# A change to a kernel

A Trainium2 kernel in raw Bass. Each change is traced through the code before it is run; then its result is given, and at the end why.

## The inputs

From the reference program:

~~~python
kernel_name = 'mk_prb_d1_jaxref_r8_0222c1'
~~~

The reference program's inputs, by name, type and shape:

~~~text
L0_attn_q_input: float32 [4, 512, 256]
L0_attn_Wq: float32 [256, 256]
L0_attn_bq: float32 [256]
L0_attn_Wk: float32 [16, 256]
L0_attn_bk: float32 [16]
L0_attn_Wv: float32 [16, 256]
L0_attn_bv: float32 [16]
L0_attn_Wo: float32 [256, 256]
L0_attn_bo: float32 [256]
L0_ffn_w_router: float32 [256, 32]
L0_ffn_corr_bias: float32 [32]
L0_ffn_gate_w: float32 [32, 256, 176]
L0_ffn_up_w: float32 [32, 256, 176]
L0_ffn_down_w: float32 [32, 176, 256]
L0_ffn_sh_gate_w: float32 [256, 352]
L0_ffn_sh_up_w: float32 [256, 352]
L0_ffn_sh_down_w: float32 [352, 256]
~~~

## The kernel

This version passes the check below. Parts that the changes do not touch are left out, as marked.

~~~python
from contextlib import ExitStack
import numpy as np
import concourse.bass as bass
from concourse import mybir
F32 = mybir.dt.float32
BF16 = mybir.dt.bfloat16
F16 = mybir.dt.float16
U32 = mybir.dt.uint32
I32 = mybir.dt.int32
ALU = mybir.AluOpType
ACT = mybir.ActivationFunctionType
AX = mybir.AxisListType.X
P = 128
B, T, D = 4, 512, 256
NTOK = B * T
NT = NTOK // P
IT = T // P
KC = D // P
NH, HD = 16, 16
E, M = 32, 176
# ... lines 21 to 28 stand in the diff
ROW = D + E
HUGE = 3e38
BIG = 1e30
EPS = 1e-5
SCALE = 0.25
ST_GROUP = 4
class Stream:
    def __init__(self, sem):
        self.sem, self.count, self.ops, self.seen = sem, 0, [], {}
    def __call__(self, op, after=(), signal=True):
        waits = []
        for token in after:
            if token is None:
                continue
            sem, value = token
            if self.seen.get(id(sem), 0) < value:
                self.seen[id(sem)] = value
                waits.append((sem, value))
        if signal:
            self.count += 1
        self.ops.append((waits, op, (self.sem, 1) if signal else None))
        return (self.sem, self.count) if signal else None
    def dma(self, op, sem, after=()):
        self(op, after, signal=False)
        sem[1] += 16
        self.ops[-1] = (self.ops[-1][0], op, (sem[0], 16))
        return (sem[0], sem[1])
    def wait(self, after):
        self(None, after, signal=False)
    def play(self, eng):
        for waits, op, inc in self.ops:
            for sem, value in waits:
                eng.wait_ge(sem, value)
            if op is not None:
# ... lines 63 to 70 stand in the diff
            return ctx.enter_context(nc.sbuf_tensor(name, shape, dt))
        def dsem(name):
            return [ctx.enter_context(nc.semaphore(name)), 0]
        weights = sb("weights", [P, E * WCOL])
        top = [EARLY * WCOL]
        def carve(shape, dt=F32, parts=P):
            n = int(np.prod(shape))
            words = (n * mybir.dt.size(dt) + 31) // 32 * 8
            v = weights[0:parts, top[0]:top[0] + words]
            top[0] += words
            if dt != F32:
                v = v.bitcast(dt)
            v = v[:, 0:n]
            names = "abcd"[:len(shape)]
            if len(shape) > 1:
                v = v.rearrange(f"p ({' '.join(names)}) -> p {' '.join(names)}",
                                **dict(zip(names, shape)))
# ... lines 88 to 115 stand in the diff
        var = carve([NT])
        scores = carve([NT, E])
        sfc = carve([NT, E + 2])
        pairs = carve([2, NT, G])
        gsum = carve([NT, G + 4])
        top8 = carve([NT, 8])
        gsel = carve([NT, G + 4])
        masked = carve([NT, E + 2])
        picked = carve([NT, E + 2])
        sel = carve([NT, E])
        selb = carve([NT, E], BF16)
        comb = carve([NT, E])
# ... lines 128 to 130 left out
        ends = carve([E])
        offs = carve([E])
        pos = carve([NT, E])
        pos8 = carve([NT, 8])
# ... lines 135 to 153 stand in the diff
        mrow = carve([3, P])
        mpart = carve([2, 3, P], BF16)
        lrec = carve([2, IT, ST_GROUP])
        xin = carve([NT, D])
        xin_flat = xin.rearrange("p t d -> p (t d)")
        pexp = [xin_flat[:, i * 2 * T:(i + 1) * 2 * T].rearrange("p (a b) -> p a b", a=2) for i in range(4)]
        NXN = 8
# ... lines 161 to 172 stand in the diff
            v = xflat[:, slot_at[0]:slot_at[0] + n]
            slot_at[0] += n
            return v
        NXG = 8
        xg = [slot_view(ROW) for _ in range(NXG)]
        xgT = [slot_view(D).rearrange("p (a b) -> p a b", a=KC) for _ in range(2)]
        sg = [slot_view(M) for _ in range(2)]
        hh = [slot_view(M) for _ in range(2)]
        hT = [slot_view(2 * P).rearrange("p (a b) -> p a b", a=2) for _ in range(2)]
        NY = 6
        ys = [attT[:, 0, D * i:D * i + D] for i in range(NY)]
        assert slot_at[0] <= KC * NTOK
        bank = ctx.enter_context(nc.psum_tensor("bank", [P, 8, 512], F32))
        rows_d = nc.dram_tensor("rows_d", [NTOK, ROW], F32).ap()
        q_d = nc.dram_tensor("q_d", [B, 3, D, T], BF16).ap()
        k_d = nc.dram_tensor("k_d", [B, 3, HD, T], BF16).ap()
# ... lines 189 to 204 stand in the diff
        huge = [pool(lambda e, v=v: e.memset(v, HUGE)) for v in (sfc, masked, gsum)][-1]
        zero = dve(lambda e: e.memset(zero_sb, 0.0))
        free = [None] * 8
        xnT_ready, xn_read, row_out = [], [None] * NXN, [None] * 4
        row_s = [dsem(f"row_s{i}") for i in range(4)]
        rstd_ready = [None] * (NT // 2)
        def statistics(g):
            for t in (2 * g, 2 * g + 1):
                st = dve(lambda e, t=t: e.bn_stats(stats[:, t, :], xin[:, t, :]), [x_in[g]])
                ag = dve(lambda e, t=t: e.bn_aggr(mv[:, t, :], stats[:, t, :]), [st])
            ve = pool(lambda e: e.tensor_scalar(rstd[:, 2 * g:2 * g + 2], mv[:, 2 * g:2 * g + 2, 1], EPS, None,
                                                ALU.add), [ag])
            rstd_ready[g] = pool(lambda e: e.tensor_tensor(rstd[:, 2 * g:2 * g + 2], rstd[:, 2 * g:2 * g + 2],
                                                           var[:, 2 * g:2 * g + 2], ALU.pow), [ve, power])
        def normalize(g):
            for t in (2 * g, 2 * g + 1):
                s = t % NXN
                nm = dve(lambda e, t=t, s=s: e.tensor_scalar(xn[:, s, :], xin[:, t, :], mv[:, t, 0:1],
                                                             rstd[:, t:t + 1], ALU.subtract, ALU.mult),
                         [rstd_ready[g], xn_read[s], row_out[g % 4]])
# ... lines 225 to 232 stand in the diff
                    bank[:, b, 0:D].rearrange("p (a b) -> p a b", a=KC)), [tr])
                xnT_ready.append(free[b])
            s = 2 * g % NXN
            row_out[g % 4] = act.dma(lambda e: e.dma_start(
# ... lines 237 to 247 stand in the diff
        proj_unit = [0]
        def project(b, c, q):
            rows = P if c < KC else HD
            for k in range(KC):
# ... lines 252 to 270 stand in the diff
            wrote_qk[b].append(parts_free[i])
        def stack(b):
            for r in range(6):
                sp.dma(lambda e, r=r: e.dma_start(
                    qs[b % 2][16 * r:16 * r + 16, :, :],
                    q_d[b, QP[r]].rearrange("(d h) t -> d h t", h=NH)), stk_s[b % 4],
                    wrote_qk[b] + [st_read[b - 2] if b >= 2 else None])
                stacked[b] = sp.dma(lambda e, r=r: e.dma_start(
                    ks[b % 2][16 * r:16 * r + 16, :], k_d[b, KP[r]]), stk_s[b % 4])
        values_ready, scored = [None] * 2, [None] * 2
        def values_and_logits(h):
            b = 6 + h
            for t in range(8 * h, 8 * h + 8):
# ... lines 284 to 290 stand in the diff
                v_sb[:, 8 * h:8 * h + 8, 0:HD], vr[:, :, 0:HD],
                bv_sb.unsqueeze(1).to_broadcast([P, 8, HD]), ALU.add), [mm, vones])
            free[b] = scored[h] = act(lambda e, h=h, vr=vr: e.activation(
                scores[:, 8 * h:8 * h + 8, :], vr[:, :, HD:HD + E], ACT.Sigmoid), [mm, values_ready[h]])
        tok = {}
        grp = sfc[:, :, 0:E].rearrange("p t (g k) -> p t g k", k=GE)
        def route_groups():
            cb_b = cb_sb.unsqueeze(1).to_broadcast([P, NT, E])
            prev = dve(lambda e: e.tensor_tensor(sfc[:, :, 0:E], scores, cb_b, ALU.add), scored + [huge])
            for n, (a, c) in enumerate(((0, 1), (0, 2), (0, 3), (1, 2), (1, 3), (2, 3))):
                dst = gsum[:, :, 0:G] if n == 0 else pairs[:, 0]
# ... lines 302 to 321 left out
        comb_s = dsem("comb_s")
# ... lines 323 to 329 left out
        def route_ranks():
# ... lines 331 to 333 left out
            for t in range(NT - 1):
                n = NT - 1 - t
                rk = pe(lambda e, t=t, n=n: e.matmul(
                    bank[:, 4, (t + 1) * E:].rearrange("p (t e) -> p t e", e=E), mask_sb[:, 4, :],
                    selb[:, t, :].unsqueeze(1).to_broadcast([P, n, E]), start=False, stop=True,
                    skip_group_check=True), signal=(n == 1))
            tot = pe(lambda e: e.matmul(bank[:, 5, :], mask_sb[:, 4, :], selb2, start=True, stop=True), [free[5]])
            c1 = free[5] = dve(lambda e: e.tensor_reduce(
                cnt, bank[:, 5, :].rearrange("p (t e) -> p e t", e=E), AX, ALU.add), [tot])
            tok["rank"] = free[4] = dve(lambda e: e.tensor_copy(
# ... lines 344 to 350 stand in the diff
                     [tok["ntile"]])
            c5 = dve(lambda e: e.tensor_reduce(offs, cmp_a, AX, ALU.add), [c4])
            c6 = tok["ends"] = dve(lambda e: e.tensor_tensor(ends, offs, ntile, ALU.add), [c5])
            tok["offs"] = dve(lambda e: e.tensor_scalar(offs, offs, float(P), 1.0, ALU.mult, ALU.add), [c6])
        def route_places():
            p1 = dve(lambda e: e.tensor_tensor(pos, pos, offs.unsqueeze(1).to_broadcast([P, NT, E]), ALU.add),
                     [tok["rank"], tok["offs"]])
            p2 = dve(lambda e: e.tensor_tensor(pos, pos, sel, ALU.mult), [p1])
            for t in range(NT):
                p3 = dve(lambda e, t=t: e.max(pos8[:, t, :], pos[:, t, :]), [p2])
            k6 = slice(0, TOPK)
            p4 = dve(lambda e: e.tensor_scalar(posu[:, :, k6], pos8[:, :, k6], -1.0, None, ALU.add), [p3])
            p5 = dve(lambda e: e.tensor_scalar(hiu[:, :, k6], posu[:, :, k6], 7, None, ALU.logical_shift_right), [p4])
            p6 = dve(lambda e: e.tensor_scalar(lou[:, :, k6], posu[:, :, k6], P - 1, None, ALU.bitwise_and), [p4])
            dve(lambda e: e.tensor_copy(hi[:, :, k6], hiu[:, :, k6]), [p5])
            tok["places"] = dve(lambda e: e.tensor_copy(lo[:, :, k6], lou[:, :, k6]), [p6])
        def route_experts():
# ... lines 368 to 389 stand in the diff
                                                start=(q == 0), stop=(q == NOH - 1)),
                        [tok["slot_marks"], tok["row_marks"], free[7]], signal=(q == NOH - 1))
            oh_read[0] = mm
            if b == 0:
                free[7] = dve(lambda e: e.tensor_copy(table, bank[:, 7, 0:P]), [mm])
            else:
                free[7] = dve(lambda e: e.tensor_tensor(table, bank[:, 7, 0:P], table, ALU.add), [mm, tok["table"]])
            tok["table"] = free[7]
        S_BANKS, O_BANK, X_BANK = (4, 5), 6, 7
        unit = [0]
        red = [None] * B
        def max_units(b):
# ... lines 402 to 406 left out
            def run(i, h0, nh):
# ... lines 408 to 410 left out
                for h in range(h0, h0 + nh):
# ... lines 412 to 415 left out
                    mm = pe(lambda e, o=o: e.matmul(
                        bank[:, sbk, o + w - P:o + w], mask_sb[:, 0, :], mask_sb[:, 1, :],
                        start=False, stop=True, skip_group_check=True), [masks_ready], signal=(h == h0 + nh - 1))
                red[b] = free[sbk] = dve(lambda e: e.tensor_reduce(
                    mx[:, b % 2, h0:h0 + nh, i],
                    bank[:, sbk, 0:nh * w].rearrange("p (h s) -> p h s", h=nh), AX, ALU.max),
                    [mm, max_read[b % 2]])
            return [lambda a=a: run(*a) for a in units]
        max_s = [dsem(f"max_s{i}") for i in range(2)]
        max_read, mpart_free, max_in = [None, None], [None, None], [None] * B
        def max_rows(b):
            i = b % 2
# ... lines 428 to 434 stand in the diff
            r1 = dve(lambda e: e.tensor_tensor(mrow[0:n, 1, :], mrow[0:n, 0, :], mpart[0:n, i, 0, :], ALU.subtract), [h1])
            m1 = dve(lambda e: e.tensor_copy(mpart[0:n, i, 1, :], mrow[0:n, 1, :]), [r1])
            l1 = dve(lambda e: e.tensor_tensor(mpart[0:n, i, 2, :], mrow[0:n, 1, :], mpart[0:n, i, 1, :], ALU.subtract), [m1])
            for j in range(3):
                mpart_free[i] = max_in[b] = sp.dma(lambda e, j=j: e.dma_start(
                    qs[i][96 + j:97 + j, :, :].rearrange("p h (i t) -> p (h i) t", t=P),
                    mpart[0:n, i, j, :]), max_s[i], [l1])
# ... lines 442 to 446 left out
        attT_ready = [None] * B
        def attend(b, between):
            i2 = b % 2
            def scores_of(g, j, pair):
                c0, w = j * P, T - j * P
                s2 = su[0] % 2
# ... lines 453 to 455 left out
                for k in range(2):
# ... lines 457 to 461 left out
                    mm = pe(lambda e, sbk=sbk: e.matmul(
# ... lines 463 to 470 left out
            places = 3 * len(steps) - 9
            at = [0, 0]
# ... lines 473 to 494 left out
            heads_out(b, *turned)
            for half in range(2):
                xb = 6 + half
                for i in range(2 * half, 2 * half + 2):
# ... lines 499 to 505 stand in the diff
            att_free[0] = tr
            attT_ready[b] = free[7]
        att_done = [None]
        def value(b, g, j, made):
            c0, w = j * P, T - j * P
            for k in range(ST_GROUP):
                px, ex = made[k // 2]
                mm = pe(lambda e, k=k, px=px: e.matmul(
                    bank[32 * k:32 * k + 32, O_BANK, c0:T], v_sb[:, b * IT + j, :],
                    pexp[px][:, k % 2, 0:w], start=(j == 0), stop=True, skip_group_check=True),
                    [ex, values_ready[1], free[O_BANK]], signal=(k == ST_GROUP - 1))
            for px, _ in made:
                p_free[px] = mm
            if j < IT - 1:
                return None
            s = g % 2
            free[O_BANK] = act(lambda e: e.copy(o_sb[:, s, :], bank[:, O_BANK, :]), [mm, o_free[s]])
            return g, free[O_BANK]
        def heads_out(b, g, copied):
# ... lines 525 to 531 stand in the diff
            d1 = dve(lambda e: e.tensor_scalar(lrec[:, s], o4[:, :, :, HD], 1.0 / BIG, None, ALU.max), [tr])
            d2 = dve(lambda e: e.reciprocal(lrec[:, s], lrec[:, s]), [d1])
            att_done[0] = free[X_BANK] = dve(lambda e: e.tensor_tensor(
                att[:, :, g * 64:g * 64 + 64].rearrange("p i (h c) -> p i h c", h=ST_GROUP),
                o4[:, :, :, 0:HD], lrec[:, s].unsqueeze(3).to_broadcast([P, IT, ST_GROUP, HD]), ALU.mult),
                [d2, att_free[0]])
        def pieces(*calls):
# ... lines 539 to 551 stand in the diff
                out.append(f)
                upto = len(b) * (i + 1) // len(a)
                out += b[j:upto]
                j = upto
            return out
        statistics(0)
        for g in range(2):
            statistics(g + 1)
            normalize(g)
        for c in range(KC + 1):
# ... lines 562 to 568 stand in the diff
            normalize(g)
        for f in merged(max_units(0), pieces(*[(project, 1, c, 6 + c % 2) for c in range(KC + 1)], (stack, 1),
                                             (values_and_logits, 0), (values_and_logits, 1),
# ... lines 572 to 575 left out
        route_top(gsum, gsel, "gsum", 0)
        LEAD = 4
        extra = {
# ... lines 579 to 588 stand in the diff
                between = extra[b][:LEAD] + merged(max_units(b + 1), extra[b][LEAD:]) + pieces((max_rows, b + 1))
            else:
                between = extra[b]
            attend(b, between)
            if b + 2 < B:
                stack(b + 2)
        table_ready, rows_full, experts = tok["table"], tok["rows_full"], tok["experts"]
        acc_init = tok["acc_init"]
        t1 = dve(lambda e: e.tensor_scalar(gidx[:, :], table, -1.0, 0.0, ALU.add, ALU.max), [table_ready])
        t2 = dve(lambda e: e.tensor_scalar(tabm[:, 0], table, 0.0, col_sb[:, 1:2], ALU.is_equal, ALU.mult), [t1])
        t3 = dve(lambda e: e.tensor_scalar(tabm[:, 1], table, -1.0, None, ALU.add), [t2])
# ... lines 600 to 665 stand in the diff
        def slot_a(i):
            s, s2 = i % NXG, i % 2
# ... lines 668 to 676 stand in the diff
            gb = 2 + s2
            expert_of(pe, i, "pe")
            for k in range(KC):
                mm = pe(lambda e, k=k, i=i: e.matmul(
                    bank[:, gb, 0:2 * M], xgT[s2][:, k, :],
                    wflat[:, bass.ds(regs["pe", i] * WCOL + k * 2 * M, 2 * M)],
                    start=(k == 0), stop=(k == KC - 1)), [cp, free[gb]] + loaded + [experts], signal=(k == KC - 1))
            xT_free[s2] = mm
            sa = act(lambda e: e.activation(sg[s2], bank[:, gb, 0:M], ACT.Silu), [mm, sg_free[s2]])
            hm = dve(lambda e: e.tensor_tensor(hh[s2], sg[s2], bank[:, gb, M:2 * M], ALU.mult), [sa, hh_free[s2]])
            sg_free[s2] = free[gb] = hm
            return hm
        def slot_c(i, hm):
            s2 = i % 2
# ... lines 691 to 697 stand in the diff
                     [tr, hT_free[s2]])
            free[hb] = cp
            return cp
        def slot_d(i, cp):
            s, s2, y = i % NXG, i % 2, i % NY
            yb = 6 + s2
            for k in range(2):
                mm = pe(lambda e, k=k, i=i: e.matmul(
                    bank[:, yb, 0:D], hT[s2][0:MC, k, :],
                    wflat[0:MC, bass.ds(regs["pe", i] * WCOL + GU + k * D, D)],
                    start=(k == 0), stop=(k == 1)), [cp, free[yb]], signal=(k == 1))
            hT_free[s2] = mm
# ... lines 710 to 716 stand in the diff
            y_free[y] = pool.dma(lambda e, i=i: e.indirect_dma_start(
                out=acc_d[a][:, :], out_offset=bass.IndirectOffsetOnAxis(ap=sidx[:, i:i + 1], axis=0),
                in_=ys[y], in_offset=None, compute_op=ALU.add), y_s[y], [yw] + added[a])
            added[a] = [y_free[y]]
        A, Bq, Cq = {}, {}, {}
        for i in range(NSLOT + 3):
            if i + AHEAD < NSLOT:
                gather(i + AHEAD)
# ... lines 725 to 732 left out
        f_s = [dsem(f"f_s{i}") for i in range(4)]
        o_s = [dsem(f"o_s{i}") for i in range(4)]
        done = []
        last_mm = [(pe.sem, pe.count)]
        for c in range(4):
            fin = [weights[:, (2 * c + a) * 4 * D:(2 * c + a + 1) * 4 * D].rearrange("p (t d) -> p t d", d=D)
                   for a in range(2)]
            rows = slice(c * 4 * P, (c + 1) * 4 * P)
# ... lines 741 to 743 left out
            ad = dve(lambda e, f=fin: e.tensor_tensor(f[0], f[0], f[1], ALU.add), [ld])
            done.append(sp.dma(lambda e, f=fin, r=rows: e.dma_start(
                out[r, :].rearrange("(t p) d -> p t d", p=P), f[0]), o_s[c], [ad]))
        sp.wait(done)
        block = ctx.enter_context(nc.Block())
        block.sync(sp.play)
        block.scalar(act.play)
        block.vector(dve.play)
        block.gpsimd(pool.play)
# ... lines 753 to 758 stand in the diff
    masks = np.ones((P, 5, P), np.float32)
    masks[:, 0] = np.eye(P)
    masks[:, 1] = np.where(p[None, :] < p[:, None], 0.0, -BIG)
    masks[:, 2] = masks[:, 1].T
    masks[:, 3] = p[:, None] < p[None, :]
    jc = np.broadcast_to(np.arange(NT, dtype=np.float32) * P, (P, E, NT))
    ltri = np.broadcast_to((np.arange(E)[None, :] < np.arange(E)[:, None]).astype(np.float32), (P, E, E))
    col = np.zeros((P, 4), np.float32)
    col[:, 0] = p
    col[:, 1] = NTOK + 1 + p
    iota = np.broadcast_to(p.astype(np.float16), (P, P))
    return dict(ident=ident, masks=masks, jc=jc, ltri=ltri, col=col, iota=iota)
def kernel(**inputs):
    import concourse.bacc as bacc
    from concourse.bass_utils import run_bass_kernel_spmd
# ... lines 774 to 793 stand in the diff
            for k, v in arrays.items()]
    y = nc.dram_tensor("out_y", (NTOK, D), F32, kind="ExternalOutput").ap()
    build(nc, *args, y)
    r = run_bass_kernel_spmd(nc, [arrays], core_ids=[0])
    return r.results[0]["out_y"].reshape(B, T, D)
~~~

## The check

Each version is built for the chip and then run in the instruction-level simulator with its race detector on. The run must end, and the outputs must be finite and agree with the reference within bounds. A version can fail by a data race, a semaphore race, a deadlock, NaN or inf, wrong values, a read of memory that it has not written, or a refusal by the build. The simulator fills memory that was never written with NaN and refuses most reads of bytes that still belong to an earlier tile.

## Change 1, to the kernel above

~~~diff
--- before.py
+++ after.py
@@ -21,8 +21,11 @@
 MC = M // 2
 G, GE = 8, 4
 TOPK, TOPG = 6, 4
-EARLY = 3
-LATE2 = 28
+EARLY = 4
+MID = EARLY + 4
+PIECES = 6
+NPB = 3
+NHB, NOB = 5, 9
 WCOL = KC * 2 * M + 2 * D
 GU = KC * 2 * M
 NSLOT = (NTOK * TOPK) // P + E - 1
@@ -63,8 +66,7 @@
                 ins = op(eng)
                 if inc:
                     ins.then_inc(*inc)
-def build(nc, x, wq, wk, wvr, wo, bq, bk, bv, bo, cb, wts, sgu, sdn,
-          ident, masks, jc, ltri, col, iota, out):
+def build(nc, x, first, proj, tables, iota, shared, sdn, wts, out):
     ctx = ExitStack()
     with ctx:
         def sb(name, shape, dt=F32):
@@ -88,28 +90,26 @@
             return v
         xnT = sb("xnT", [P, KC, NTOK])
         attT = sb("attT", [P, KC, NTOK])
-        sgu_sb = sb("sgu_sb", [P, KC, 4 * M])
+        def parted(whole, shapes):
+            at, views = 0, []
+            for shape in shapes:
+                n = int(np.prod(shape))
+                v = whole[:, at:at + n]
+                views.append(v.rearrange("p (a b) -> p a b", b=shape[-1]) if len(shape) > 1 else v)
+                at += n
+            assert at == whole.shape[1]
+            return views
+        first_sb = sb("first_sb", [P, P + 4])
+        id_sb, col_sb = parted(first_sb, ((P,), (4,)))
+        shared_sb = sb("shared_sb", [P, D + KC * D + KC * 4 * M])
+        bo_sb, wo_sb, sgu_sb = parted(shared_sb, ((D,), (KC, D), (KC, 4 * M)))
         sdn_sb = sb("sdn_sb", [MC, 4, D])
-        id_sb = sb("id_sb", [P, P])
-        bo_sb = sb("bo_sb", [P, D])
-        wo_sb = sb("wo_sb", [P, KC, D])
-        col_sb = sb("col_sb", [P, 4])
+        sh_act = sb("sh_act", [MC, 2, T])
         gidx = sb("gidx", [P, P], U32)
         sidx = sb("sidx", [P, P], U32)
         erow = sb("erow", [1, P], I32)
-        wq_sb = carve([KC, D])
-        wk_sb = carve([KC, HD])
-        wvr_sb = carve([KC, HD + E])
-        bq_sb = carve([2])
-        bk_sb = carve([1])
-        bv_sb = carve([HD])
-        cb_sb = carve([E])
-        mask_sb = carve([5, P], BF16)
-        jc_sb = carve([E, NT])
-        ltri_sb = carve([E, E])
-        iota_sb = carve([P], F16)
-        zero_sb = carve([D])
-        masks32 = carve([5, P])
+        tables_sb = carve([E * NT + E * E + 5 * P])
+        jc_sb, ltri_sb, masks32 = parted(tables_sb, ((E, NT), (E, E), (5, P)))
         stats = carve([NT, 6])
         mv = carve([NT, 2])
         rstd = carve([NT])
@@ -135,19 +135,25 @@
         posu = carve([NT, 8], U32)
         hiu = carve([NT, 8], U32)
         lou = carve([NT, 8], U32)
-        hi = carve([NT, 8])
-        lo = carve([NT, 8])
         ecmp = carve([E])
         ecol = carve([2])
+        assert top[0] >= MID * WCOL
+        mask_sb = carve([5, P], BF16)
+        iota_sb = carve([P], F16)
+        zero_sb = carve([D])
+        proj_sb = carve([KC * D + KC * HD + KC * (HD + E) + KC + 1 + HD + E])
+        wq_sb, wk_sb, wvr_sb, bq_sb, bk_sb, bv_sb, cb_sb = parted(
+            proj_sb, ((KC, D), (KC, HD), (KC, HD + E), (KC,), (1,), (HD,), (E,)))
         table = carve([P])
         tokid = carve([NT])
         tabm = carve([2, P])
+        hi = carve([NT, 8])
+        lo = carve([NT, 8])
         NOH = IT * TOPK
         oh = carve([NOH, 2, P], F16)
         v_sb = carve([NT, 2 * HD])
-        q32 = carve([2, T])
-        r32 = carve([2, T])
-        parts_sb = carve([2, 3, T], BF16)
+        q32 = carve([NPB, T])
+        parts_sb = carve([NPB, 3, T], BF16)
         qs = [carve([NH, T], BF16) for _ in range(2)]
         ks = [carve([T], BF16) for _ in range(2)]
         mx = carve([2, NH, IT])
@@ -161,12 +167,13 @@
         xn = carve([NXN, D])
         o_sb = xn[:, 0:4, :].rearrange("p (a b) d -> p a (b d)", a=2)
         att = xn[:, 4:8, :]
-        assert top[0] <= E * WCOL, (top[0] - E * WCOL)
-        top[0] = LATE2 * WCOL
-        sh_act = carve([2, T])
-        sh_h = carve([4, T])
-        ores = carve([2, D])
-        assert top[0] <= E * WCOL
+        assert top[0] <= E * WCOL, top[0] - E * WCOL
+        top[0] = EARLY * WCOL
+        hidden = [carve([T]) for _ in range(NHB)]
+        ores = [carve([D]) for _ in range(NOB)]
+        assert top[0] <= MID * WCOL
+        last_hidden = [attT[:, 1, 0:T], attT[:, 1, T:2 * T], attT[:, 1, 2 * T:3 * T], attT[:, 0, 0:T]]
+        last_ores = [attT[:, 0, T + i * D:T + (i + 1) * D] for i in range(IT)]
         slot_at = [0]
         xflat = xnT[:, :, :].rearrange("p a b -> p (a b)")
         def slot_view(n):
@@ -189,16 +196,15 @@
         acc_d = [nc.dram_tensor(f"acc_d{i}", [NTOK + P, D], F32).ap() for i in range(2)]
         sems = {n: ctx.enter_context(nc.semaphore(n)) for n in ("pe_s", "act_s", "dve_s", "pool_s", "sp_s")}
         pe, act, dve, pool, sp = (Stream(sems[n]) for n in ("pe_s", "act_s", "dve_s", "pool_s", "sp_s"))
-        const_s, const2_s = dsem("const_s"), dsem("const2_s")
-        x_s = [dsem(f"x_s{i}") for i in range(8)]
-        x_v = x.rearrange("(g t p) d -> g p t d", t=2, p=P)
-        x_in = [sp.dma(lambda e, g=g: e.dma_start(xin[:, 2 * g:2 * g + 2, :], x_v[g]), x_s[g]) for g in range(8)]
-        for dst, src in ((id_sb[:, :], ident), (wq_sb, wq), (bq_sb, bq), (wk_sb, wk), (bk_sb[0:HD, :], bk),
-                         (wvr_sb, wvr), (bv_sb, bv), (cb_sb, cb), (col_sb[:, :], col)):
-            consts = act.dma(lambda e, d=dst, s=src: e.dma_start(d, s), const_s)
-        for dst, src in ((masks32, masks), (jc_sb, jc), (ltri_sb, ltri), (iota_sb, iota),
-                         (bo_sb[:, :], bo), (wo_sb[:, :, :], wo), (sgu_sb[:, :, :], sgu), (sdn_sb[:, :, :], sdn)):
-            consts2 = act.dma(lambda e, d=dst, s=src: e.dma_start(d, s), const2_s)
+        x_v = x.rearrange("(t p) d -> p t d", p=P)
+        x_in = [None] * (NT // 2)
+        for n, (t0, t1) in enumerate(((0, 2), (2, 4), (4, 8), (8, 12), (12, 16))):
+            landed = sp.dma(lambda e, t0=t0, t1=t1: e.dma_start(xin[:, t0:t1, :], x_v[:, t0:t1, :]), dsem(f"x_s{n}"))
+            x_in[t0 // 2:t1 // 2] = [landed] * ((t1 - t0) // 2)
+        first_in, proj_in, tables_in, iota_in, shared_in, sdn_in = [
+            act.dma(lambda e, d=dst, s=src: e.dma_start(d, s), dsem(f"const_s{n}"))
+            for n, (dst, src) in enumerate(((first_sb[:, :], first), (proj_sb, proj), (tables_sb, tables),
+                                            (iota_sb, iota), (shared_sb[:, :], shared), (sdn_sb[:, :, :], sdn)))]
         power = pool(lambda e: e.memset(var, -0.5))
         vones = pool(lambda e: e.memset(v_sb, 1.0))
         kones = [dve(lambda e, i=i: e.memset(ks[i][96:128, :], 1.0)) for i in range(2)]
@@ -225,8 +231,8 @@
                 b = t % 4
                 for k in range(KC):
                     tr = pe(lambda e, s=s, k=k, b=b: e.transpose(bank[:, b, k * P:(k + 1) * P],
-                                                                 xn[:, s, k * P:(k + 1) * P], id_sb[:, :]),
-                            [nm, consts, free[b]], signal=(k == KC - 1))
+                                                                 xn[:, s, k * P:(k + 1) * P], id_sb),
+                            [nm, first_in, free[b]], signal=(k == KC - 1))
                 xn_read[s] = tr
                 free[b] = act(lambda e, t=t, b=b: e.copy(
                     xnT[:, :, t * P:(t + 1) * P],
@@ -237,11 +243,11 @@
                 rows_d[2 * g * P:(2 * g + 2) * P, 0:D].rearrange("(t p) d -> p t d", p=P),
                 xn[:, s:s + 2, :]), row_s[g % 4], [nm])
         init_s = dsem("init_s")
-        w_s = [dsem(f"w_s{i}") for i in range(3)]
-        qk_s = [dsem(f"qk_s{i}") for i in range(2)]
+        w_s = dsem("w_early_s")
+        qk_s = [dsem(f"qk_s{i}") for i in range(NPB)]
         stk_s = [dsem(f"stk_s{i}") for i in range(4)]
         stacked = [None] * B
-        parts_free = [None, None]
+        parts_free, q32_free = [None] * NPB, [None] * NPB
         QP, KP = (0, 0, 1, 1, 0, 2), (0, 1, 0, 1, 2, 0)
         st_read = [None] * B
         wrote_qk = [[] for _ in range(B)]
@@ -252,19 +258,20 @@
                 w = wq_sb[:, k, c * P:(c + 1) * P] if c < KC else wk_sb[:, k, :]
                 mm = pe(lambda e, w=w, k=k: e.matmul(
                     bank[0:rows, q, :], w, xnT[:, k, b * T:(b + 1) * T], start=(k == 0), stop=(k == KC - 1)),
-                    [xnT_ready[4 * b + 3], consts, free[q]], signal=(k == KC - 1))
-            i = proj_unit[0] % 2
+                    [xnT_ready[4 * b + 3], proj_in, free[q]], signal=(k == KC - 1))
+            i = proj_unit[0] % NPB
+            subtract = dve if b == 0 else pool
             proj_unit[0] += 1
             bias = bq_sb[:, c:c + 1] if c < KC else bk_sb[0:HD, 0:1]
             free[q] = q1 = dve(lambda e: e.tensor_scalar(
                 q32[0:rows, i, :], bank[0:rows, q, :], bias, SCALE if c < KC else 1.0, ALU.add, ALU.mult),
-                [mm, parts_free[i]])
+                [mm, proj_in, q32_free[i]])
             h1 = act(lambda e: e.copy(parts_sb[0:rows, i, 0, :], q32[0:rows, i, :]), [q1, parts_free[i]])
-            r1 = pool(lambda e: e.tensor_tensor(r32[0:rows, i, :], q32[0:rows, i, :], parts_sb[0:rows, i, 0, :],
-                                                ALU.subtract), [h1, parts_free[i]])
-            m1 = act(lambda e: e.copy(parts_sb[0:rows, i, 1, :], r32[0:rows, i, :]), [r1])
-            l1 = pool(lambda e: e.tensor_tensor(parts_sb[0:rows, i, 2, :], r32[0:rows, i, :],
-                                                parts_sb[0:rows, i, 1, :], ALU.subtract), [m1])
+            r1 = subtract(lambda e: e.tensor_tensor(q32[0:rows, i, :], q32[0:rows, i, :],
+                                                    parts_sb[0:rows, i, 0, :], ALU.subtract), [h1])
+            m1 = act(lambda e: e.copy(parts_sb[0:rows, i, 1, :], q32[0:rows, i, :]), [r1])
+            q32_free[i] = l1 = subtract(lambda e: e.tensor_tensor(
+                parts_sb[0:rows, i, 2, :], q32[0:rows, i, :], parts_sb[0:rows, i, 1, :], ALU.subtract), [m1])
             dst = q_d[b, :, c * P:(c + 1) * P, :] if c < KC else k_d[b]
             parts_free[i] = sp.dma(lambda e: e.dma_start(
                 dst.rearrange("a p t -> p a t"), parts_sb[0:rows, i, :, :]), qk_s[i], [l1])
@@ -284,7 +291,7 @@
                 for k in range(KC):
                     mm = pe(lambda e, t=t, k=k, b=b: e.matmul(
                         bank[:, b, (t % 8) * 48:(t % 8) * 48 + 48], xnT[:, k, t * P:(t + 1) * P], wvr_sb[:, k, :],
-                        start=(k == 0), stop=(k == KC - 1)), [xnT_ready[t], consts, free[b]],
+                        start=(k == 0), stop=(k == KC - 1)), [xnT_ready[t], proj_in, free[b]],
                         signal=(k == KC - 1))
             vr = bank[:, b, 0:384].rearrange("p (t c) -> p t c", t=8)
             values_ready[h] = dve(lambda e, h=h, vr=vr: e.tensor_tensor(
@@ -344,7 +351,7 @@
                 pos, bank[:, 4, :].rearrange("p (t e) -> p t e", e=E)), [rk])
             ca = cmp_a[:, :, 0:NT]
             c2 = dve(lambda e: e.tensor_tensor(ca, cnt.unsqueeze(2).to_broadcast([P, E, NT]), jc_sb, ALU.is_gt),
-                     [c1, consts2])
+                     [c1, tables_in])
             tok["ntile"] = dve(lambda e: e.tensor_reduce(ntile, ca, AX, ALU.add), [c2])
         def route_offsets():
             c4 = dve(lambda e: e.tensor_tensor(cmp_a, ltri_sb, ntile.unsqueeze(1).to_broadcast([P, E, E]), ALU.mult),
@@ -368,22 +375,23 @@
             e1 = dve(lambda e: e.tensor_scalar(ecmp, ends, col_sb[:, 0:1], None, ALU.is_le), [tok["ends"]])
             e2 = dve(lambda e: e.tensor_reduce(ecol[:, 0:1], ecmp, AX, ALU.add), [e1])
             e3 = dve(lambda e: e.tensor_scalar(ecol[:, 1:2], ecol[:, 0:1], float(E - 1), None, ALU.min), [e2])
-            e4 = pe(lambda e: e.matmul(bank[0:1, 5, 0:P], ecol[:, 1:2], id_sb[:, :], start=True, stop=True),
+            e4 = pe(lambda e: e.matmul(bank[0:1, 5, 0:P], ecol[:, 1:2], id_sb, start=True, stop=True),
                     [e3, free[5]])
             tok["experts"] = free[5] = dve(lambda e: e.tensor_copy(erow[:, :], bank[0:1, 5, 0:P]), [e4])
-        for t in range(NT):
-            tk = dve(lambda e, t=t: e.tensor_scalar(tokid[:, t:t + 1], col_sb[:, 0:1], float(t * P + 1), None,
-                                                    ALU.add), [consts])
         oh_read = [None]
+        def token_numbers():
+            for t in range(NT):
+                tok["numbers"] = dve(lambda e, t=t: e.tensor_scalar(
+                    tokid[:, t:t + 1], col_sb[:, 0:1], float(t * P + 1), None, ALU.add), [first_in])
         def one_hots(b, rows):
             for q in rows:
                 t, k = b * IT + q // TOPK, q % TOPK
                 tok["slot_marks"] = pool(lambda e, q=q, t=t, k=k: e.tensor_scalar(
                     oh[:, q, 0, :], iota_sb, hi[:, t, k:k + 1], None, ALU.is_equal),
-                    [tok["places"], oh_read[0], consts2])
+                    [tok["places"], oh_read[0], iota_in])
                 tok["row_marks"] = dve(lambda e, q=q, t=t, k=k: e.tensor_scalar(
                     oh[:, q, 1, :], iota_sb, lo[:, t, k:k + 1], tokid[:, t:t + 1], ALU.is_equal, ALU.mult),
-                    [tk, tok["places"], oh_read[0], consts2])
+                    [tok["numbers"], tok["places"], oh_read[0], iota_in])
         def table_part(b):
             for q in range(NOH):
                 mm = pe(lambda e, q=q: e.matmul(bank[:, 7, 0:P], oh[:, q, 1, :], oh[:, q, 0, :],
@@ -428,7 +436,7 @@
             n = NH * IT
             cl = dve(lambda e: e.tensor_scalar(mx[:, i], mx[:, i], -BIG / 10, -1.0, ALU.max, ALU.mult), [red[b]])
             tr = pe(lambda e: e.transpose(bank[0:n, X_BANK, 0:P], mx[:, i].rearrange("p h i -> p (h i)"),
-                                          id_sb[:, :]), [cl, free[X_BANK]])
+                                          id_sb), [cl, free[X_BANK]])
             max_read[i] = tr
             m0 = free[X_BANK] = dve(lambda e: e.tensor_copy(mrow[0:n, 0, :], bank[0:n, X_BANK, 0:P]), [tr])
             h1 = dve(lambda e: e.tensor_copy(mpart[0:n, i, 0, :], mrow[0:n, 0, :]), [m0, mpart_free[i]])
@@ -499,7 +507,7 @@
                     for c in range(KC):
                         tr = pe(lambda e, i=i, c=c, xb=xb: e.transpose(
                             bank[:, xb, ((i % 2) * KC + c) * P:((i % 2) * KC + c + 1) * P],
-                            att[:, i, c * P:(c + 1) * P], id_sb[:, :]), [att_done[0], free[xb]])
+                            att[:, i, c * P:(c + 1) * P], id_sb), [att_done[0], free[xb]])
                 free[xb] = act(lambda e, half=half, xb=xb: e.copy(
                     attT[:, :, b * T + half * 2 * P:b * T + (half + 1) * 2 * P].rearrange("p c (i t) -> p i c t", t=P),
                     bank[:, xb, :].rearrange("p (i c t) -> p i c t", i=2, c=KC)), [tr])
@@ -525,7 +533,7 @@
             s = g % 2
             for i in range(IT):
                 tr = pe(lambda e, i=i: e.transpose(bank[:, X_BANK, i * P:(i + 1) * P],
-                                                   o_sb[:, s, i * P:(i + 1) * P], id_sb[:, :]),
+                                                   o_sb[:, s, i * P:(i + 1) * P], id_sb),
                         [copied, free[X_BANK]], signal=(i == IT - 1))
             o_free[s] = tr
             o4 = bank[:, X_BANK, :].rearrange("p (i h c) -> p i h c", i=IT, h=ST_GROUP)
@@ -539,13 +547,59 @@
             return [lambda f=f, args=args: f(*args) for f, *args in calls]
         def table_pieces(b):
             return pieces(*[(one_hots, b, range(q, q + 4)) for q in range(0, NOH, 4)], (table_part, b))
+        acc_s = [dsem(f"acc_s{i}") for i in range(4)]
+        act_free, hidden_ready, down_done, stored = [None, None], {}, [None] * B, [None] * NT
+        gu_unit = [0]
+        after_routing = []
+        def routing_done():
+            after_routing.extend([(e.sem, e.count) for e in (pe, act, dve, pool)] + [tok["rows_full"]])
+        def gate_up(b, c, pb):
+            for up in range(2):
+                for k in range(KC):
+                    mm = pe(lambda e, up=up, k=k: e.matmul(
+                        bank[0:MC, pb + up, :], sgu_sb[:, k, up * 2 * M + c * MC:up * 2 * M + (c + 1) * MC],
+                        xnT[:, k, b * T:(b + 1) * T], start=(k == 0), stop=(k == KC - 1)),
+                        [free[pb + up], shared_in], signal=(k == KC - 1))
+            s = gu_unit[0] % 2
+            gu_unit[0] += 1
+            n = b * 4 + c
+            if b < B - 1:
+                h, released = hidden[n % NHB], [down_done[(n - NHB) // 4] if n >= NHB else None]
+            else:
+                h, released = last_hidden[c], [down_done[(0, 1, 2, 0)[c]]]
+            sa = act(lambda e: e.activation(sh_act[:, s, :], bank[0:MC, pb, :], ACT.Silu), [mm, act_free[s]])
+            free[pb] = sa
+            hm = dve(lambda e: e.tensor_tensor(h[0:MC, :], sh_act[:, s, :], bank[0:MC, pb + 1, :], ALU.mult),
+                     [sa] + released + after_routing)
+            act_free[s] = free[pb + 1] = hm
+            hidden_ready[n] = (h, hm)
+        def down(b, i, ob):
+            t = b * IT + i
+            for c in range(4):
+                h, ready = hidden_ready[4 * b + c]
+                pe(lambda e, c=c, h=h: e.matmul(
+                    bank[:, ob, 0:D], h[0:MC, i * P:(i + 1) * P], sdn_sb[:, c, :],
+                    start=(c == 0), stop=False), [ready, free[ob], sdn_in], signal=False)
+            for k in range(KC):
+                mm = pe(lambda e, k=k: e.matmul(
+                    bank[:, ob, 0:D], attT[:, k, t * P:(t + 1) * P], wo_sb[:, k, :],
+                    start=False, stop=(k == KC - 1)), [attT_ready[b]], signal=(k == KC - 1))
+            if i == IT - 1:
+                down_done[b] = mm
+            if b < B - 1:
+                r, released = ores[t % NOB], [stored[t - NOB] if t >= NOB else None]
+            else:
+                r, released = last_ores[i], [down_done[B - 2]]
+            a1 = free[ob] = dve(lambda e: e.tensor_tensor(r, bank[:, ob, 0:D], bo_sb, ALU.add),
+                                [mm, shared_in] + released + after_routing)
+            stored[t] = pool.dma(lambda e: e.dma_start(acc_d[0][t * P:(t + 1) * P, :], r), acc_s[t % 4], [a1])
         def start_accumulators():
             sp.dma(lambda e: e.dma_start(acc_d[1][0:NTOK, :], x), init_s)
             for a in range(2):
                 tok["acc_init"] = sp.dma(lambda e, a=a: e.dma_start(acc_d[a][NTOK:NTOK + P, :], zero_sb),
                                          init_s, [zero])
         def early_weights():
-            sp.dma(lambda e: e.dma_start(weights[:, 0:EARLY * WCOL], wts[:, 0:EARLY * WCOL]), w_s[0])
+            sp.dma(lambda e: e.dma_start(weights[:, 0:EARLY * WCOL], wts[:, 0:EARLY * WCOL]), w_s)
         def merged(a, b):
             out, j = [], 0
             for i, f in enumerate(a):
@@ -562,7 +616,7 @@
             project(0, c, 6 + c % 2)
         stack(0)
         statistics(3)
-        masks_ready = act(lambda e: e.copy(mask_sb, masks32), [consts2])
+        masks_ready = act(lambda e: e.copy(mask_sb, masks32), [tables_in])
         for g in range(2, NT // 2):
             if g + 2 < NT // 2:
                 statistics(g + 2)
@@ -579,10 +633,11 @@
             0: pieces((route_top, gsum, gsel, "gsum", 1), (route_mask,), (route_top, masked, picked, "masked", 0),
                       (route_top, masked, picked, "masked", 1), (route_combine,),
                       *[(project, 2, c, X_BANK) for c in range(KC + 1)]),
-            1: pieces((route_ranks,), (route_offsets,), (route_places,), (route_experts,),
+            1: pieces((route_ranks,), (route_offsets,), (route_places,), (route_experts,), (routing_done,),
+                      (token_numbers,),
                       *[(project, 3, c, X_BANK) for c in range(KC + 1)]),
             2: table_pieces(0) + table_pieces(1),
-            3: table_pieces(2) + table_pieces(3),
+            3: merged(table_pieces(2) + table_pieces(3), pieces(*[(gate_up, 0, c, 4) for c in range(3)])),
         }
         for b in range(B):
             if b + 1 < B:
@@ -600,66 +655,47 @@
         indices = dve(lambda e: e.tensor_tensor(sidx[:, :], tabm[:, 0], tabm[:, 1], ALU.add), [t3])
         quiet = [(s.sem, s.count) for s in (pe, act, dve, pool)] + [
             rows_full, acc_init] + parts_free + row_out + mpart_free
-        sp.dma(lambda e: e.dma_start(weights[:, EARLY * WCOL:LATE2 * WCOL], wts[:, EARLY * WCOL:LATE2 * WCOL]),
-               w_s[1], quiet)
-        acc_s = [dsem(f"acc_s{i}") for i in range(2)]
-        act_free, h_free = [None, None], None
-        out_free = [None, None]
-        for b in range(B):
-            for c in range(4):
-                for up in range(2):
-                    pb = up + 2 * (c % 2)
-                    for k in range(KC):
-                        mm = pe(lambda e, c=c, up=up, k=k, b=b, pb=pb: e.matmul(
-                            bank[0:MC, pb, :], sgu_sb[:, k, up * 2 * M + c * MC:up * 2 * M + (c + 1) * MC],
-                            xnT[:, k, b * T:(b + 1) * T], start=(k == 0), stop=(k == KC - 1)),
-                            [free[pb], quiet[1], quiet[2]], signal=(k == KC - 1))
-                s = c % 2
-                sa = act(lambda e, s=s, pb=pb: e.activation(sh_act[0:MC, s, :], bank[0:MC, pb - 1, :], ACT.Silu),
-                         [mm, act_free[s]] + quiet)
-                free[pb - 1] = sa
-                hm = dve(lambda e, s=s, c=c, pb=pb: e.tensor_tensor(
-                    sh_h[0:MC, c, :], sh_act[0:MC, s, :], bank[0:MC, pb, :], ALU.mult), [sa, h_free] + quiet)
-                act_free[s] = free[pb] = hm
-            for i in range(IT):
-                t = b * IT + i
-                r, ob = t % 2, 4 + t % 2
-                for c in range(4):
-                    pe(lambda e, c=c, i=i, ob=ob: e.matmul(
-                        bank[:, ob, 0:D], sh_h[0:MC, c, i * P:(i + 1) * P], sdn_sb[:, c, :],
-                        start=(c == 0), stop=False), [hm, free[ob]], signal=False)
-                for k in range(KC):
-                    mm = pe(lambda e, k=k, t=t, ob=ob: e.matmul(
-                        bank[:, ob, 0:D], attT[:, k, t * P:(t + 1) * P], wo_sb[:, k, :],
-                        start=False, stop=(k == KC - 1)), [attT_ready[b]], signal=(k == KC - 1))
-                h_free = mm
-                a1 = free[ob] = dve(lambda e, r=r, ob=ob: e.tensor_tensor(
-                    ores[:, r, :], bank[:, ob, 0:D], bo_sb[:, :], ALU.add), [mm, out_free[r]] + quiet)
-                out_free[r] = act.dma(lambda e, r=r, t=t: e.dma_start(acc_d[0][t * P:(t + 1) * P, :], ores[:, r, :]),
-                                     acc_s[r], [a1])
-        sh_done = mm
-        late2 = sp.dma(lambda e: e.dma_start(weights[:, LATE2 * WCOL:], wts[:, LATE2 * WCOL:]), w_s[2],
-                       [sh_done] + out_free)
-        loaded = [(w_s[0][0], 16), (w_s[1][0], 16), late2]
+        cuts = [MID + (E - MID) * i // PIECES for i in range(PIECES + 1)]
+        loaded = [(w_s[0], 16)]
+        for i, (e0, e1) in enumerate(zip(cuts, cuts[1:])):
+            loaded.append(sp.dma(lambda e, a=e0 * WCOL, b=e1 * WCOL: e.dma_start(weights[:, a:b], wts[:, a:b]),
+                                 dsem(f"w_late_s{i}"), quiet if i < 2 else [loaded[i - 1]]))
+        AHEAD = 4
         g_s = [dsem(f"g_s{i}") for i in range(NXG)]
         y_s = [dsem(f"y_s{i}") for i in range(NY)]
         gathered, xg_free = [None] * NSLOT, [None] * NXG
-        added = [out_free + [acc_init], [acc_init]]
         def gather(i):
             s = i % NXG
             gathered[i] = pool.dma(lambda e, i=i, s=s: e.indirect_dma_start(
                 out=xg[s], out_offset=None, in_=rows_d[:, :],
                 in_offset=bass.IndirectOffsetOnAxis(ap=gidx[:, i:i + 1], axis=0)),
-                g_s[s], [xg_free[s], indices, rows_full, sh_done] + row_out)
+                g_s[s], [xg_free[s], indices, rows_full, xnT_read] + row_out)
+        for c in range(3, 4):
+            gate_up(0, c, 0)
+        for b in range(B):
+            if b + 1 < B:
+                gate_up(b + 1, 0, 2)
+            for i in range(IT):
+                down(b, i, 6 + i % 2)
+            if b + 1 < B:
+                for c in range(1, 4):
+                    gate_up(b + 1, c, 2 * ((c + 1) % 2))
+            if b == B - 2:
+                late2 = sp.dma(lambda e: e.dma_start(
+                    weights[:, EARLY * WCOL:MID * WCOL], wts[:, EARLY * WCOL:MID * WCOL]), dsem("w_mid_s"),
+                    [down_done[b]] + stored[:(B - 1) * IT])
+                loaded.append(late2)
+                xnT_read = (pe.sem, pe.count)
+                for i in range(AHEAD):
+                    gather(i)
+        sh_done = down_done[B - 1]
         regs = {}
         def expert_of(s, i, name, emax=E - 1):
             def load(e, i=i):
                 regs[name, i] = e.value_load(erow[0:1, i:i + 1], min_val=0, max_val=emax)
             s.ops.append(([], lambda e, f=load: f(e), None))
         y_free = [None] * NY
-        AHEAD = 4
-        for i in range(AHEAD):
-            gather(i)
+        added = [stored + [acc_init], [acc_init]]
         xT_free, sg_free, hh_free, hT_free = [None] * 2, [None] * 2, [None] * 2, [None] * 2
         wflat = weights
         stage = {}
@@ -668,9 +704,9 @@
             tb = s2
             for k in range(KC):
                 tr = pe(lambda e, k=k: e.transpose(bank[:, tb, k * P:(k + 1) * P], xg[s][:, k * P:(k + 1) * P],
-                                                   id_sb[:, :]), [gathered[i], free[tb]], signal=(k == KC - 1))
+                                                   id_sb), [gathered[i], free[tb]], signal=(k == KC - 1))
             free[tb] = cp = act(lambda e: e.copy(xgT[s2], bank[:, tb, 0:D].rearrange("p (a b) -> p a b", a=KC)),
-                                [tr, xT_free[s2], sh_done])
+                                [tr, xT_free[s2], xnT_read])
             return tr, cp
         def slot_b(i, cp):
             s2 = i % 2
@@ -691,7 +727,7 @@
             hb = 4 + s2
             for k in range(2):
                 tr = pe(lambda e, k=k: e.transpose(bank[0:MC, hb, k * P:(k + 1) * P],
-                                                   hh[s2][:, k * MC:(k + 1) * MC], id_sb[:, :]),
+                                                   hh[s2][:, k * MC:(k + 1) * MC], id_sb),
                         [hm, free[hb]], signal=(k == 1))
             hh_free[s2] = tr
             cp = dve(lambda e: e.tensor_copy(hT[s2][0:MC], bank[0:MC, hb, 0:2 * P].rearrange("p (a b) -> p a b", a=2)),
@@ -710,7 +746,7 @@
             expert_of(dve, i, "dve")
             dve.ops.append(([], lambda e: None, None))
             yw = dve(lambda e, i=i: e.tensor_scalar(ys[y], bank[:, yb, 0:D], xg[s][:, bass.ds(regs["dve", i] + D, 1)],
-                                                    None, ALU.mult), [mm, y_free[y], experts, sh_done])
+                                                    None, ALU.mult), [mm, y_free[y], experts, sh_done] + (stored[-IT:] if i < NY else []))
             free[yb] = yw
             xg_free[s] = yw
             a = i % 2
@@ -753,6 +789,8 @@
         block.tensor(pe.play)
 def chunked(a, k):
     return np.ascontiguousarray(a.reshape(k, a.shape[0] // k, -1).transpose(1, 0, 2))
+def side_by_side(*parts):
+    return np.concatenate([p.reshape(P, -1) for p in parts], 1)
 def constants():
     p = np.arange(P)
     ident = np.eye(P, dtype=np.float32)
@@ -774,20 +812,23 @@
     a = {k.removeprefix("L0_").removeprefix("attn_").removeprefix("ffn_"): np.asarray(v) for k, v in inputs.items()}
     def rows(v):
         return np.broadcast_to(v, (P, v.shape[0]))
-    wq = a["Wq"].reshape(NH, HD, D).transpose(1, 0, 2).reshape(D, D)
-    bq = a["bq"].reshape(NH, HD).T.reshape(KC, P).T
     gu = np.stack([a["gate_w"], a["up_w"]], 2).reshape(E, KC, P, 2 * M).transpose(2, 0, 1, 3).reshape(P, E, GU)
     dn = a["down_w"].reshape(E, 2, MC, D).transpose(2, 0, 1, 3).reshape(MC, E, 2 * D)
     dn = np.concatenate([dn, np.zeros((P - MC, E, 2 * D), dn.dtype)], 0)
     wts = np.concatenate([gu, dn], 2).reshape(P, E * WCOL)
+    c = constants()
     arrays = dict(
         x=a["q_input"].reshape(NTOK, D),
-        wq=chunked(wq.T, KC), wk=chunked(a["Wk"].T, KC),
-        wvr=chunked(np.concatenate([a["Wv"].T, a["w_router"]], 1), KC),
-        wo=chunked(a["Wo"].T, KC), bq=bq, bk=a["bk"].reshape(HD, 1), bv=rows(a["bv"]), bo=rows(a["bo"]),
-        cb=rows(a["corr_bias"]), wts=wts,
-        sgu=chunked(np.concatenate([a["sh_gate_w"], a["sh_up_w"]], 1), KC), sdn=chunked(a["sh_down_w"], 4),
-        **constants())
+        first=side_by_side(c["ident"], c["col"]),
+        proj=side_by_side(chunked(a["Wq"].reshape(NH, HD, D).transpose(1, 0, 2).reshape(D, D).T, KC),
+                          chunked(a["Wk"].T, KC),
+                          chunked(np.concatenate([a["Wv"].T, a["w_router"]], 1), KC),
+                          a["bq"].reshape(NH, HD).T.reshape(KC, P).T,
+                          np.tile(a["bk"], P // HD), rows(a["bv"]), rows(a["corr_bias"])),
+        tables=side_by_side(c["jc"], c["ltri"], c["masks"]), iota=c["iota"],
+        shared=side_by_side(rows(a["bo"]), chunked(a["Wo"].T, KC),
+                            chunked(np.concatenate([a["sh_gate_w"], a["sh_up_w"]], 1), KC)),
+        sdn=chunked(a["sh_down_w"], 4), wts=wts)
     arrays = {f"in_{k}": np.ascontiguousarray(v) for k, v in arrays.items()}
     nc = bacc.Bacc("TRN2", target_bir_lowering=False, num_devices=1)
     args = [nc.dram_tensor(k, v.shape, mybir.dt.from_np(v.dtype), kind="ExternalInput").ap()
~~~

### Trace

1. Hunks in order.
 - Constants: EARLY 3→4, MID=8, PIECES=6, NPB=3, NHB=5, NOB=9; LATE2 removed.
 - `build` arguments merge: first, proj, tables, iota, shared, sdn, wts.
 - `parted` views; `first_sb`, `shared_sb`, `tables_sb`, `sh_act` become buffers or carves.
 - `mask_sb`, `iota_sb`, `zero_sb`, `proj_sb`, `hi`, `lo` move past `assert top[0] >= MID * WCOL`.
 - `q32`/`parts_sb` get 3 slots, `r32` goes. `hidden`/`ores` overlay weights columns EARLY..MID; `last_hidden`/`last_ores` overlay attT.
 - Input DMAs: one semaphore each; x in five pieces.
 - `project`: in-place subtract on dve or pool.
 - `token_numbers`, `routing_done`, `gate_up`, `down` added; the shared expert moves partly into attend(3).
 - Late weights in six pieces plus `w_mid_s`; gathers move earlier; `stored` replaces `out_free`.

2. Weight layout. WCOL = 2·352+512 = 1216 words; E·WCOL = 38912 words = 155648 bytes per partition. Other buffers: xnT 16384, attT 16384, first_sb 528, shared_sb (256+512+1408)·4 = 8704, sdn_sb 4096, sh_act 4096, gidx, sidx and erow 512 each. Sum: 155648+32768+528+8704+4096+4096+1536 = 207376 bytes. Usable is about 208 KiB = 212992. The margin is about 5,400 bytes, so the space fits.

3. Does the carve fit E·WCOL? Start 4·1216=4864 words. tables_sb 512+1024+640=2176 → 7040. stats 96, mv 32, rstd 16, var 16 → 7200. scores 512, sfc 544, pairs 256, gsum 192, top8 128, gsel 192, masked 544, picked 544, sel 512, selb 256, comb 512 → 11392. MID·WCOL = 9728 is already passed, so that assert holds. The remaining big ones: proj_sb 512+32+96+3+48=691→696, oh 24·2·128 F16=3072, v_sb 512, q32 1536, parts_sb 2304, qs 2·4096, ks 512, xin 4096, xn 2048, mask 320. That is about 23300 on 11392, near 34700, plus mrow 384, mpart 384, cmp_a 1024 and small or unprinted ones. It stays under 38912 with the visible names; pieces at 128–130 and 153–161 are partly unseen.

4. Which views lie in the EARLY..MID overlay, words 4864..9728? These are tables_sb, stats, mv, rstd, var, scores, sfc, pairs, gsum, top8, gsel, masked and part of picked. `hidden` takes 5·512=2560 words and `ores` 9·256=2304; total 4864, exactly the region, so the assert holds.

5. Is any overlay byte used after `routing_done`? scores through picked are routing buffers, finished by `route_combine` in extra[0]. jc_sb and ltri_sb are read in `route_ranks`/`route_offsets`, extra[1], before `routing_done`. masks32 is read once by act. rstd and mv are used by `normalize` and var by `statistics`, finished earlier. `hi`, `lo`, `table`, `tokid` and `mask_sb`, which outlive routing, were moved after the assert. `posu`, `hiu` and `lou` end with `route_places`, and sit past 9728 anyway. `ecmp`/`ecol` also end with `route_experts`. The comb output goes through `rows_full`, in the `after_routing` list. The first writers, `hm` in gate_up and `a1` in down, wait on `after_routing`; this question closes there.

6. Is `after_routing` populated when read? `routing_done` is in extra[1], gate_up in extra[3]. `tok["rows_full"]` must be set by then; its setter is left out, but route_combine is in extra[0] and the old code read it after the loop. `[(e.sem, e.count)]` counts signaled operations already appended, so no future value is awaited.

7. PSUM banks in attend(3). Old code gave banks 4,5 to S_BANKS; with `gate_up(0, c, 4)` both 4 and 5 are used during b=3. Scores of attend choose `s2 = su[0] % 2`, with their use left out. max_units used bank `sbk` in parallel for b<3, and in b=3 there are no max_units, so the banks they used are idle. Printed lines name S_BANKS as (4,5), next to table_parts on 7 and O_BANK 6; max_units write `sbk` and set `free[sbk]`, so gate_up's wait `free[pb + up]` covers the last user of 4 and 5. Attend's score banks cannot be seen; route_ranks used 4 and 5 in extra[1] as well, as did `e4`, inside attend. So 4 and 5 are shared there with `free` tokens.

8. gate_up: matmul waits `free[pb+up]`; the up=0 group's last matmul signals, `mm` is the later one. `sa` frees pb, `hm` frees pb+1. hidden slot: n%5, n=0..11, released `down_done[(n-5)//4]`. n=5: slot 0 held n=0, b=0 → down_done[0]. n=11: slot 1 held n=6, b=1 → down_done[1]. Program order: n=4 is emitted before down(0): slot 4 is fresh. n=5..7 come after down(0). n=8 (emitted before down(1)): slot 3 held n=3, b=0, done. n=9..11 hold n=4..6, emitted after down(1). All tokens exist.

9. Last batch: b=3, h=last_hidden. c=0 is emitted before down(2): attT[:,1,0:512] is tokens of batch 0; down_done[0]. c=1 → attT[1] batch 1, down_done[1]; c=2 → batch 2, down_done[2]; c=3 → attT[0] batch 0, down_done[0]. The indices (0,1,2,0) match. last_ores: attT[0], T+iD, i=0..3 spans 512..1536, batches 1 and 2, released by down_done[2]. down(3) reads attT batch 3 columns 1536..2048, untouched.

10. `ores`: 9 slots, t=0..11, released `stored[t-9]`. acc_s is 4 semaphores by t%4: store t and t+4 share one. Could a wait for t be met by a mix? Waiting `stored[t-9]` at 16·k while t-5 (same semaphore) is in flight: stored[0] target 16 on acc_s[0]; stores 4 and 8 on acc_s[0] are issued by pool without waiting for 0. At t=9, `a1` waits acc_s[0]≥16, and increments of 0, 4 and 8 may all be outstanding.

11. Does that break something? The DMAs are issued from pool on one queue; the Trainium skill states that two DMAs in flight sharing one semaphore can satisfy a wait for 16 by partial counts of the later one. Store 4's dependency is only its own `[a1]`, and a1 of t=4 waits nothing on store 0 (`stored[t-NOB]` is None). So no line orders store 4 after store 0 lands. The wait at t=9 (value 16, later increments reach 48) can be met by different increments. Likewise t=10 waits acc_s[1]≥16 and t=11 acc_s[2]≥16. The old code had two semaphores, and `out_free[r]` gated each next store on its semaphore, so that was clean.

12. Are such shared counts already present? const_s in the base held nine DMAs and waited on the total only; stk_s likewise, and max_s too. Those wait on the full count, where no ambiguity exists. In project, qk_s[i] store waits l1, after h1 waited parts_free[i]: each is serialized. So intermediate waiting with overlap is new to acc_s. Does another wait on dve cover it? The `late2` wait is on sp. `Stream.seen` only drops waits. `a1` of t=9 waits mm(9), whose PE chain includes `free[ob]` and hidden tokens, none of which involve a store. Nothing orders store 4 after store 0.

13. Remaining: x_s split: x_in index g 0,1,2-3,4-5,6-7 matches. `proj_in` added to q1 for the bias; values bias reaches through mm by PE. cb_sb comes through scored. `xnT_read = (pe.sem, pe.count)` follows gate_up(3), the last xnT reader; gathers follow it. ys in attT: the first six wait `stored[-IT:]`, plus sh_done. Late pieces: `quiet` captures pe/act/dve/pool counts after attend; region MID.. does not meet hidden. mid piece waits stored[:12], whose final counts per semaphore are 48, but store 12 on acc_s[0] also may add later.

14. The riskiest item is acc_s: four semaphores for sixteen stores, twelve of them on nine slots, where a wait for 16 coexists with a second unordered +16. The simulator's check for a wait that different increments can meet applies on every schedule, since it rests on missing ordering. A completion order on the pool queue might be credited by the checker, leaving some chance of a pass; the page's statement is that DMAs through one queue are not ordered. The forecast is a semaphore race.

Verdict before the run: it fails with a semaphore race (chance of passing: 36 in 100).

### Result

The version failed with a semaphore race.

~~~text
SemaphoreRace: DVE (I-2304) waits for semaphore $132 acc_s0 >= 16, which can be met by Pool (I-5302) (incremented it to 16) and also by Pool (I-5318) (incremented it to 48): on hardware the wait may pass after either.
~~~

## Trying a fix

Steps 10 and 11 found it: `acc_s0 >= 16` on DVE is the wait for `stored[0]` at t=9; 16 and 48 fit stores 0 and 8. Sharing by `t % 4` also spoils `late2` and `added`. Each awaited store gets its own semaphore; `t % NOB` alone would still pair 3 with 12.

~~~diff
--- before.py
+++ after.py
@@ -548,5 +548,5 @@
         def table_pieces(b):
             return pieces(*[(one_hots, b, range(q, q + 4)) for q in range(0, NOH, 4)], (table_part, b))
-        acc_s = [dsem(f"acc_s{i}") for i in range(4)]
+        acc_s = [dsem(f"acc_s{i}") for i in range(NT)]
         act_free, hidden_ready, down_done, stored = [None, None], {}, [None] * B, [None] * NT
         gu_unit = [0]
@@ -593,5 +593,5 @@
             a1 = free[ob] = dve(lambda e: e.tensor_tensor(r, bank[:, ob, 0:D], bo_sb, ALU.add),
                                 [mm, shared_in] + released + after_routing)
-            stored[t] = pool.dma(lambda e: e.dma_start(acc_d[0][t * P:(t + 1) * P, :], r), acc_s[t % 4], [a1])
+            stored[t] = pool.dma(lambda e: e.dma_start(acc_d[0][t * P:(t + 1) * P, :], r), acc_s[t], [a1])
         def start_accumulators():
             sp.dma(lambda e: e.dma_start(acc_d[1][0:NTOK, :], x), init_s)
~~~

Each of the sixteen stores now raises only its own semaphore to 16, so no other increment can meet a wait in `a1`, `late2`, `added` or `yw`. The patch takes twelve more semaphores; the reported number 132 leaves room below 256. Buffer sizes do not change. What remains is a second fault hidden by the first, in the unseen score banks or an overlay, since the overlays whose lines are printed have ordered writers. Chance of passing: 84 in 100.

The patched version passed the check.

The pass confirms that one semaphore per store removes the reported race and that no hidden fault follows in the simulator; the patched version was not run on a chip. It cures the fault without an added wait. It gives up only twelve more semaphores. The forecast's risk in attend's score banks rested on left-out lines; the run shows no fault there. `late2` and `added` read the same tokens and need no edit of their own. The try said too much of `added`: with four semaphores Pool waits there behind `yw`, and DVE waited before `yw` for `stored[-IT:]`, the full 64 on each of them, so a smaller count could not pass early.

## Why change 1 failed

The deciding rule: a wait for a count must not be reachable through increments that are ordered neither after the wait nor after the increments it counts. The message reports a breach of it, and the Trainium skill's DMA page gives the ground: a DMA issued from GpSimd posts 16 separate +1 increments, and two DMAs in flight on one semaphore can meet a wait early. Before the change each store's `a1` waited for `out_free[r]`, the previous store on that semaphore.

A chip could be harmed (not run): the skill states the early pass, and `a1` of t=9 could overwrite `ores[0]` while store 0 still reads it.

The trace in hindsight. The forecast of a semaphore race was right, and steps 10 and 11 decided it.

Step 3 is false in "153–161 are partly unseen": of the carve lines only 128 to 130 are left out; the rest stand in the printed text or the diff. Step 5 is wrong that `table` and `tokid` were moved: their lines are unchanged context in the diff, and the new assert was put in front of them. Step 7 is wrong that `e4` uses banks 4 and 5: it writes bank 5 alone. Step 12 is wrong that `max_s` is waited on at its full count: `max_s[i]` serves batches i and i+2, so its wait for 48 is an intermediate one, safe because `h1` waits for `mpart_free[i]` before the next stores.

Step 13 named the same slip at a second place: sp waits in `late2` for the count of store 8 (48) on `acc_s0` while store 12 may add. The patched version lacks it, since store 12 has `acc_s[12]` to itself.

Steps 5 to 7 leaned on left-out lines (`route_combine`, attend's banks). The patched version keeps those lines and passes, so the simulator finds no fault in them. Step 14's doubt about credit for Pool queue order is settled by the message.

To carry over. When a change lets several DMAs share a semaphore, check for every waited intermediate count that each later increment is ordered after the wait or after the increments it counts. Where one is not, give the DMAs their own semaphores, or make each DMA wait for the one before it on its semaphore.
